# A change to a kernel

A Trainium2 kernel in Tile for eight cores. Each change is traced through the code before it is run; then its result is given, and at the end why.

## The inputs

From the reference program:

~~~python
kernel_name = 'mk_decoder_preln_d1_seqx_r8_3f6fa4'
~~~

The reference program's inputs, by name, type and shape, before any split over the cores:

~~~text
x: bfloat16 [16, 256, 128]
ctx_1024: bfloat16 [16, 64, 128]
L0_attn_Wq: bfloat16 [128, 128]
L0_attn_Wk: bfloat16 [128, 128]
L0_attn_Wv: bfloat16 [128, 128]
L0_attn_Wo: bfloat16 [128, 128]
L0_attn_gamma: bfloat16 [128]
L0_attn_beta: bfloat16 [128]
L0_xattn_Wk: bfloat16 [128, 128]
L0_xattn_Wv: bfloat16 [128, 128]
L0_xattn_bv: bfloat16 [128]
L0_xattn_Wq: bfloat16 [128, 128]
L0_xattn_bq: bfloat16 [128]
L0_xattn_Wo: bfloat16 [128, 128]
L0_xattn_bo: bfloat16 [128]
L0_ffn_Wr: bfloat16 [128, 8]
L0_ffn_br: bfloat16 [8]
L0_ffn_W1: bfloat16 [8, 128, 512]
L0_ffn_b1: bfloat16 [8, 512]
L0_ffn_W2: bfloat16 [8, 512, 128]
L0_ffn_b2: bfloat16 [8, 128]
~~~

## The kernel

This version passes the check below.

~~~python
import math
from concourse import mybir
from concourse.masks import make_identity
BF = mybir.dt.bfloat16
F32 = mybir.dt.float32
ALU = mybir.AluOpType
ACT = mybir.ActivationFunctionType
AX = mybir.AxisListType
_C8 = ("core_a", "core_b", "hbm")
def input_shard_spec():
    return {"x": (_C8, None, None), "ctx_1024": (_C8, None, None)}
def kernel(tc, ins, outs):
    nc = tc.nc
    out = outs[0]
    from contextlib import ExitStack
    with ExitStack() as es:
        const = es.enter_context(tc.sbuf_pool(name="const", bufs=1))
        work = es.enter_context(tc.sbuf_pool(name="work", bufs=2))
        hp = es.enter_context(tc.sbuf_pool(name="hp", bufs=6))
        psb = es.enter_context(tc.psum_pool(name="psb", bufs=2))
        psa = es.enter_context(tc.psum_pool(name="psa", bufs=2))
        psm = es.enter_context(tc.psum_pool(name="psm", bufs=2))
        def mm(shape, dt=F32):
            return psm.tile(shape, dt, name="mm", tag="mm")
        def acc(shape, dt=F32):
            return psa.tile(shape, dt, name="acc", tag="acc")
        def vcopy(o, i):
            nc.vector.tensor_copy(o, i)
        def acopy(o, i):
            nc.scalar.copy(o, i)
        ident = const.tile([128, 128], BF, name="ident")
        make_identity(nc, ident[:])
        ones = const.tile([1, 128], BF, name="ones")
        nc.vector.memset(ones[:], 1.0)
        eps = const.tile([128, 1], F32, name="eps")
        nc.vector.memset(eps[:], 1e-5)
        vxs = [const.tile([128, 2, 16, 9], BF, name="vx%d" % b) for b in range(2)]
        xn3 = const.tile([128, 4, 128], BF, name="xn3")
        for b in range(2):
            nc.vector.memset(vxs[b][:, :, :, 8:9], 1.0)
        nc.vector.memset(xn3[:, :, 0:1], 1.0)
        vo = const.tile([128, 129], BF, name="vo")
        nc.vector.memset(vo[:, 128:129], 1.0)
        x_sb = const.tile([128, 4, 128], BF, name="x_sb")
        nc.sync.dma_start(out=x_sb[:], in_=ins["x"].rearrange("b (i p) d -> p (b i) d", p=128))
        wraw = {}
        def load_w(k, eng):
            wt = const.tile([128, 128], BF, name="raw_" + k)
            eng.dma_start(out=wt[:], in_=ins["L0_" + k][:, :])
            wraw[k] = wt
        load_w("attn_Wk", nc.scalar)
        load_w("attn_Wq", nc.sync)
        load_w("attn_Wv", nc.scalar)
        nc.scalar.preload_act_table_set("natural_log_exp_and_others")
        ctx_sb = const.tile([128, 128], BF, name="ctx_sb")
        nc.sync.dma_start(out=ctx_sb[:], in_=ins["ctx_1024"].rearrange("b s d -> (b s) d"))
        load_w("xattn_Wk", nc.sync)
        load_w("xattn_Wq", nc.sync)
        load_w("xattn_Wv", nc.sync)
        load_w("xattn_Wo", nc.sync)
        load_w("attn_Wo", nc.sync)
        def colvec(k):
            t = const.tile([128, 1], BF, name="c_" + k)
            nc.gpsimd.dma_start(out=t[:], in_=ins["L0_" + k].rearrange("(p o) -> p o", o=1))
            return t
        gam = colvec("attn_gamma")
        bet = colvec("attn_beta")
        bq = colvec("xattn_bq")
        bv = colvec("xattn_bv")
        bo = const.tile([1, 128], BF, name="bo")
        nc.gpsimd.dma_start(out=bo[:], in_=ins["L0_xattn_bo"].rearrange("(o p) -> o p", o=1))
        w1 = const.tile([128, 8, 512], BF, name="w1")
        w1r = const.tile([128, 8, 512], BF, name="w1r")
        w2 = const.tile([128, 8, 4, 128], BF, name="w2")
        wr = const.tile([128, 8], BF, name="wr")
        wrr = const.tile([128, 8], BF, name="wrr")
        b2 = const.tile([8, 128], BF, name="b2")
        nc.gpsimd.memset(w1r[0:1], 0.0)
        nc.gpsimd.memset(wrr[0:1], 0.0)
        nc.sync.dma_start(out=wr[1:128], in_=ins["L0_ffn_Wr"][1:128, :])
        nc.sync.dma_start(out=wr[0:1], in_=ins["L0_ffn_br"].rearrange("(o p) -> o p", o=1))
        nc.sync.dma_start(out=wrr[1:128], in_=ins["L0_ffn_Wr"][0:1, :].to_broadcast([127, 8]))
        nc.sync.dma_start(out=w1[0:1], in_=ins["L0_ffn_b1"].rearrange("(o e) f -> o e f", o=1))
        nc.sync.dma_start(out=b2[:], in_=ins["L0_ffn_b2"][:, :])
        for h in range(2):
            s = slice(4 * h, 4 * h + 4)
            nc.sync.dma_start(out=w1[1:128, s, :], in_=ins["L0_ffn_W1"][s, 1:128].rearrange("e d f -> d e f"))
            nc.sync.dma_start(
                out=w1r[1:128, s, :], in_=ins["L0_ffn_W1"][s, 0:1].rearrange("e d f -> d e f").to_broadcast([127, 4, 512])
            )
            nc.sync.dma_start(out=w2[:, s, :, :], in_=ins["L0_ffn_W2"][s].rearrange("e (p k) d -> p e k d", k=4))
        hm = const.tile([128, 4], F32, name="hm")
        nc.vector.tensor_reduce(hm[:], ident[:].rearrange("p (g j w) -> p j g w", g=4, j=4), axis=AX.XY, op=ALU.add)
        kdiv = const.tile([128, 8], F32, name="kdiv")
        for k in range(8):
            nc.gpsimd.memset(kdiv[:, k : k + 1], 1.0 / (k + 1))
        cmat = const.tile([128, 128], BF, name="cmat")
        nc.vector.tensor_scalar(cmat[:], ident[:], -1.0 / 128.0, None, op0=ALU.add)
        def transposed(src, pool=mm):
            p = pool([128, 128], BF)
            nc.tensor.transpose(p[:], src, ident[:])
            return p
        def wT(k, perm=False, ev=vcopy, pool=mm):
            p = transposed(wraw[k][:], pool)
            t = const.tile([128, 128], BF, name="T_" + k)
            if perm:
                ev(t[:].rearrange("p (h d) -> p h d", h=16), p[:].rearrange("p (d h) -> p h d", h=16))
            else:
                ev(t[:], p[:])
            return t
        def stats(src, name):
            st = work.tile([128, 2, 6], F32, name="st_" + name)
            mv = work.tile([128, 2, 2], F32, name="mv_" + name)
            rs = work.tile([128, 2], F32, name="rs_" + name)
            for i in range(2):
                nc.vector.bn_stats(st[:, i, :], src(i))
                nc.vector.bn_aggr(mv[:, i, :], st[:, i, :])
            nc.scalar.activation(rs[:], mv[:, :, 1], ACT.Ln, bias=eps[:])
            nc.scalar.activation(rs[:], rs[:], ACT.Exp, scale=-0.5)
            return mv, rs
        def apply_ln(dst, src, mv, rs, i):
            nc.vector.tensor_scalar(dst, src, mv[:, i, 0:1], rs[:, i : i + 1], op0=ALU.subtract, op1=ALU.mult)
        def to_T(srcs, name, ev=vcopy):
            dst = work.tile([128, 256], BF, name="T_" + name)
            p = mm([128, 256], BF)
            for i in range(2):
                nc.tensor.transpose(p[:, i * 128 : (i + 1) * 128], srcs(i), ident[:])
            ev(dst[:], p[:])
            return dst
        W = {}
        kTs, qms = {}, {}
        def ln1(b):
            xn1 = work.tile([128, 2, 128], BF, name="xn1")
            mv, rs = stats(lambda i: x_sb[:, 2 * b + i, :], "x1")
            for i in range(2):
                apply_ln(xn1[:, i, :], x_sb[:, 2 * b + i, :], mv, rs, i)
            return to_T(lambda i: xn1[:, i, :], "x1")
        def qkv_proj(b, xT):
            kT = work.tile([128, 256], BF, name="kT")
            qm = work.tile([128, 4, 256], BF, name="qm")
            pk = mm([128, 256])
            nc.tensor.matmul(pk[:], lhsT=W["kT"][:], rhs=xT[:], start=True, stop=True)
            pq = mm([128, 256])
            nc.tensor.matmul(pq[:], lhsT=W["qT"][:], rhs=xT[:], start=True, stop=True)
            vcopy(kT[:], pk[:])
            nc.scalar.activation(qm[:, 0, :], pq[:], ACT.Copy, scale=hm[:, 0:1])
            for j in range(1, 4):
                nc.vector.tensor_scalar(qm[:, j, :], pq[:], hm[:, j : j + 1], None, op0=ALU.mult)
            pv = acc([128, 2, 128])
            for t in range(2):
                nc.tensor.matmul(pv[:, t, :], lhsT=xT[:, t * 128 : (t + 1) * 128], rhs=W["vT"][:], start=True, stop=True)
            vcopy(vxs[b][:, :, :, 0:8], pv[:].rearrange("p t (h d) -> p t h d", d=8))
            kTs[b], qms[b] = kT, qm
        def attn(b):
            kT, qm, vx = kTs[b], qms[b], vxs[b]
            pv = acc([128, 2, 16, 9])
            for hpair in range(8):
                jj, gg = hpair // 2, (hpair % 2) * 2
                sc = psb.tile([128, 2, 512], F32, name="big", tag="big")
                for u in range(2):
                    r = slice(32 * (gg + u), 32 * (gg + u) + 32)
                    nc.tensor.matmul(sc[:, u, 0:128], lhsT=kT[r, 128:256], rhs=qm[r, jj, 128:256], start=True, stop=True)
                    nc.tensor.matmul(sc[:, u, 128:384], lhsT=kT[r, 0:128], rhs=qm[r, jj, 0:256], start=True, stop=True)
                pt = hp.tile([128, 2, 384], BF, name="pt", tag="pt", bufs=12)
                nc.scalar.activation(pt[:], sc[:, :, 0:384], ACT.Exp, scale=1.0 / math.sqrt(8.0))
                dg = pt[:, :, 0:256].rearrange("p u (c t) -> p u c t", c=2)
                nc.gpsimd.affine_select(
                    out=dg, in_=dg, pattern=[[0, 2], [0, 2], [1, 128]], compare_op=ALU.is_ge,
                    fill=0.0, base=0, channel_multiplier=-1,
                )
                for u in range(2):
                    h = 4 * (gg + u) + jj
                    nc.tensor.matmul(pv[:, 0, h, :], lhsT=pt[:, u, 128:256], rhs=vx[:, 0, h, :], start=True, stop=True)
                    nc.tensor.matmul(pv[:, 1, h, :], lhsT=pt[:, u, 256:384], rhs=vx[:, 0, h, :], start=True, stop=False)
                    nc.tensor.matmul(pv[:, 1, h, :], lhsT=pt[:, u, 0:128], rhs=vx[:, 1, h, :], start=False, stop=True)
            rsum = work.tile([128, 2, 16, 1], F32, name="rsum")
            qkv = work.tile([128, 2, 128], BF, name="qkv")
            nc.vector.reciprocal(rsum[:], pv[:, :, :, 8:9])
            nc.vector.tensor_tensor(
                qkv[:].rearrange("p i (h d) -> p i h d", d=8), pv[:, :, :, 0:8], rsum[:].to_broadcast([128, 2, 16, 8]), op=ALU.mult
            )
            return qkv
        sc2 = 1.0 / math.sqrt(128.0)
        def chain(b, qkv):
            qT = to_T(lambda i: qkv[:, i, :], "q")
            mv, rs = stats(lambda i: qkv[:, i, :], "q")
            x2 = work.tile([128, 2, 128], F32, name="x2")
            p = mm([128, 2, 128])
            for i in range(2):
                nc.tensor.matmul(p[:, i, :], lhsT=qT[:, i * 128 : (i + 1) * 128], rhs=W["wc"][:], start=True, stop=True)
            for i in range(2):
                nc.vector.scalar_tensor_tensor(
                    x2[:, i, :], p[:, i, :], rs[:, i : i + 1], W["xb"][:, 2 * b + i, :], op0=ALU.mult, op1=ALU.add
                )
            mv, rs = stats(lambda i: x2[:, i, :], "x2")
            xn2 = work.tile([128, 2, 128], BF, name="xn2")
            for i in range(2):
                apply_ln(xn2[:, i, :], x2[:, i, :], mv, rs, i)
            xn2T = to_T(lambda i: xn2[:, i, :], "x2")
            r = slice(b * 64, b * 64 + 64)
            p = mm([128, 256])
            nc.tensor.matmul(p[r, :], lhsT=W["A"][:, r], rhs=xn2T[:], start=True, stop=True)
            px = work.tile([128, 256], BF, name="px")
            nc.scalar.activation(px[r, :], p[r, :], ACT.Exp, scale=sc2, bias=W["cb"][r, :])
            x3 = work.tile([128, 2, 128], F32, name="x3")
            pv = acc([128, 2, 129])
            for i in range(2):
                nc.tensor.matmul(pv[:, i, :], lhsT=px[r, i * 128 : (i + 1) * 128], rhs=vo[r, :], start=True, stop=True)
            rx = work.tile([128, 2, 1], F32, name="rx")
            nc.vector.reciprocal(rx[:], pv[:, :, 128:129])
            for i in range(2):
                nc.vector.scalar_tensor_tensor(x3[:, i, :], pv[:, i, 0:128], rx[:, i, :], x2[:, i, :], op0=ALU.mult, op1=ALU.add)
            mv, rs = stats(lambda i: x3[:, i, :], "x3")
            for i in range(2):
                nc.vector.tensor_scalar(
                    xn3[:, 2 * b + i, 1:128], x3[:, i, 1:128], mv[:, i, 0:1], rs[:, i : i + 1], op0=ALU.subtract, op1=ALU.mult
                )
            xn3T = to_T(lambda i: xn3[:, 2 * b + i, :], "x3")
            return x3, xn3T
        def gates(b, xn3T, eng):
            pr = mm([128, 2, 8])
            for i in range(2):
                nc.tensor.matmul(pr[:, i, :], lhsT=xn3T[:, i * 128 : (i + 1) * 128], rhs=wr[:], start=True, stop=True)
            sh = [128, 2, 8]
            z = work.tile(sh, F32, name="z")
            nc.vector.tensor_scalar(z[:], pr[:], 0.5, None, op0=ALU.mult)
            zs = work.tile(sh, F32, name="zs")
            for i in range(2):
                nc.vector.max(zs[:, i, :], z[:, i, :])
            ca = work.tile([128, 2, 2, 16], F32, name="ca")
            cb2 = work.tile([128, 2, 2, 16], F32, name="cb2")
            nc.gpsimd.memset(ca[:], 0.0)
            nc.gpsimd.memset(cb2[:], 0.0)
            zc = work.tile(sh, F32, name="zc")
            zo = work.tile(sh, F32, name="zo")
            eng.tensor_tensor(zc[:], zs[:], zs[:, :, 0:1].to_broadcast(sh), op=ALU.subtract)
            eng.tensor_tensor(zo[:], z[:], zs[:, :, 0:1].to_broadcast(sh), op=ALU.subtract)
            eng.tensor_copy(ca[:, 0, :, 8:16], zc[:])
            eng.tensor_tensor(ca[:, 1, :, 8:16], zc[:], zc[:], op=ALU.mult)
            src, dst = ca, cb2
            for s in (1, 2, 4):
                eng.tensor_tensor(dst[:, :, :, 8:16], src[:, :, :, 8:16], src[:, :, :, 8 - s : 16 - s], op=ALU.add)
                src, dst = dst, src
            kd = kdiv[:].rearrange("p (o k) -> p o k", o=1).to_broadcast(sh)
            mean = work.tile(sh, F32, name="mean")
            dl = work.tile(sh, F32, name="dl")
            m2 = work.tile(sh, F32, name="m2")
            eng.tensor_tensor(mean[:], src[:, 0, :, 8:16], kd, op=ALU.mult)
            eng.tensor_scalar(dl[:], src[:, 1, :, 8:16], -1.0, None, op0=ALU.add)
            eng.tensor_tensor(dl[:], dl[:], kd, op=ALU.mult)
            eng.tensor_tensor(m2[:], mean[:], mean[:], op=ALU.mult)
            eng.tensor_tensor(dl[:], m2[:], dl[:], op=ALU.subtract)
            eng.tensor_scalar(dl[:], dl[:], 1e-18, None, op0=ALU.max)
            nc.scalar.activation(dl[:], dl[:], ACT.Ln)
            nc.scalar.activation(dl[:], dl[:], ACT.Exp, scale=0.5)
            tau = work.tile(sh, F32, name="tau")
            eng.tensor_tensor(tau[:], mean[:], dl[:], op=ALU.subtract)
            sup = work.tile([128, 2, 9], F32, name="sup")
            nc.gpsimd.memset(sup[:], 0.0)
            nc.vector.tensor_tensor(sup[:, :, 0:8], tau[:], zc[:], op=ALU.is_le)
            eng.tensor_tensor(m2[:], sup[:, :, 0:8], sup[:, :, 1:9], op=ALU.subtract)
            eng.tensor_tensor(m2[:], m2[:], tau[:], op=ALU.mult)
            ts = work.tile([128, 2, 1], F32, name="ts")
            nc.vector.tensor_reduce(ts[:, :, 0], m2[:], axis=AX.X, op=ALU.add)
            eng.tensor_tensor(zo[:], zo[:], ts[:].to_broadcast(sh), op=ALU.subtract)
            eng.tensor_scalar(zo[:], zo[:], 0.0, None, op0=ALU.max)
            eng.tensor_tensor(zo[:], zo[:], zo[:], op=ALU.mult)
            nc.vector.tensor_reduce(ts[:, :, 0], zo[:], axis=AX.X, op=ALU.add)
            nc.vector.reciprocal(ts[:], ts[:])
            g = work.tile(sh, F32, name="g")
            eng.tensor_tensor(zo[:], zo[:], ts[:].to_broadcast(sh), op=ALU.mult)
            eng.tensor_scalar(g[:], zo[:], 1e-9, None, op0=ALU.is_gt)
            eng.tensor_tensor(g[:], g[:], zo[:], op=ALU.mult)
            gb = work.tile(sh, BF, name="gb")
            eng.tensor_copy(gb[:], g[:])
            pg = mm([8, 256], BF)
            for i in range(2):
                nc.tensor.transpose(pg[:, i * 128 : (i + 1) * 128], gb[:, i, :], ident[:])
            gT = work.tile([8, 256], BF, name="gT")
            vcopy(gT[:], pg[:])
            return g, gT
        def ffn(b, x3, xn3T, g, gT, on_dve):
            ygs = []
            y = None
            part = work.tile([128, 2, 128], F32, name="part")
            for e in range(8):
                ph = psb.tile([128, 4, 256], F32, name="big", tag="big")
                for k in range(4):
                    nc.tensor.matmul(ph[:, k, :], lhsT=w1[:, e, k::4], rhs=xn3T[:], start=True, stop=True)
                ht = hp.tile([128, 4, 256], BF, name="ht", tag="ht", bufs=6)
                if e in on_dve:
                    nc.vector.tensor_scalar(ht[:], ph[:], 0.0, None, op0=ALU.max)
                else:
                    nc.scalar.activation(ht[:], ph[:], ACT.Relu)
                if e % 2 == 0:
                    y = acc([128, 2, 2, 128])
                for i in range(2):
                    for k in range(4):
                        nc.tensor.matmul(
                            y[:, e % 2, i, :], lhsT=ht[:, k, i * 128 : (i + 1) * 128], rhs=w2[:, e, k, :], start=(k == 0), stop=(k == 3)
                        )
                if e % 2 == 1:
                    yg = hp.tile([128, 2, 2, 128], BF, name="yg", tag="yg", bufs=4)
                    gv = g[:, :, e - 1 : e + 1].rearrange("p i e -> p e i").unsqueeze(3).to_broadcast([128, 2, 2, 128])
                    nc.vector.tensor_tensor(yg[:], y[:], gv, op=ALU.mult)
                    ygs.append(yg)
                if e == 5:
                    p = mm([128, 2, 128])
                    for i in range(2):
                        nc.tensor.matmul(p[:, i, :], lhsT=gT[:, i * 128 : (i + 1) * 128], rhs=b2[:], start=True, stop=False)
                        for n in range(6):
                            nc.tensor.matmul(p[:, i, :], lhsT=ident[:], rhs=ygs[n // 2][:, n % 2, i, :], start=False, stop=(n == 5))
                    nc.vector.tensor_tensor(part[:], p[:], x3[:], op=ALU.add)
            ob = work.tile([128, 256], BF, name="ob")
            p = mm([128, 256])
            for n in range(2):
                nc.tensor.matmul(
                    p[:], lhsT=ident[:], rhs=ygs[3][:, n].rearrange("p i d -> p (i d)"), start=(n == 0), stop=(n == 1)
                )
            nc.vector.tensor_tensor(ob[:], p[:], part[:].rearrange("p i d -> p (i d)"), op=ALU.add)
            return ob
        W["kT"] = wT("attn_Wk", ev=acopy)
        W["qT"] = wT("attn_Wq", ev=acopy)
        xT0 = ln1(0)
        W["vT"] = wT("attn_Wv", perm=True)
        qkv_proj(0, xT0)
        xT1 = ln1(1)
        qkv0 = attn(0)
        qkv_proj(1, xT1)
        woT_f = const.tile([128, 128], BF, name="woT_f")
        woT = const.tile([128, 128], BF, name="woT")
        p = transposed(wraw["attn_Wo"][:])
        vcopy(woT_f[:], p[:])
        nc.vector.tensor_scalar(woT[:], p[:], gam[:], None, op0=ALU.mult)
        p = mm([128, 128])
        nc.tensor.matmul(p[:], lhsT=cmat[:], rhs=woT[:], start=True, stop=True)
        W["wc"] = const.tile([128, 128], BF, name="wc")
        vcopy(W["wc"][:], p[:])
        betb = const.tile([128, 128], BF, name="betb")
        nc.gpsimd.tensor_copy(betb[:], bet[:].to_broadcast([128, 128]))
        p = mm([128, 128])
        nc.tensor.matmul(p[:], lhsT=betb[:], rhs=woT_f[:], start=True, stop=True)
        W["xb"] = const.tile([128, 4, 128], F32, name="xb")
        nc.vector.tensor_tensor(W["xb"][:], p[:].unsqueeze(1).to_broadcast([128, 4, 128]), x_sb[:], op=ALU.add)
        wk2T = wT("xattn_Wk")
        wv2T = wT("xattn_Wv")
        wo2T = wT("xattn_Wo")
        p = transposed(ctx_sb[:])
        ctxT = const.tile([128, 128], BF, name="ctxT")
        vcopy(ctxT[:], p[:])
        p = mm([128, 128])
        nc.tensor.matmul(p[:], lhsT=wk2T[:], rhs=ctxT[:], start=True, stop=True)
        kpT = const.tile([128, 128], BF, name="kpT")
        vcopy(kpT[:], p[:])
        p = mm([128, 128])
        nc.tensor.matmul(p[:], lhsT=wraw["xattn_Wq"][:], rhs=kpT[:], start=True, stop=True)
        W["A"] = const.tile([128, 128], BF, name="A")
        vcopy(W["A"][:], p[:])
        p = mm([128, 1])
        nc.tensor.matmul(p[:], lhsT=kpT[:], rhs=bq[:], start=True, stop=True)
        W["cb"] = const.tile([128, 1], F32, name="cb")
        nc.vector.tensor_scalar(W["cb"][:], p[:], sc2, None, op0=ALU.mult)
        p = mm([128, 128])
        nc.tensor.matmul(p[:], lhsT=wv2T[:], rhs=ctxT[:], start=True, stop=True)
        vT2 = const.tile([128, 128], BF, name="vT2")
        nc.vector.tensor_scalar(vT2[:], p[:], bv[:], None, op0=ALU.add)
        p = mm([128, 128])
        nc.tensor.matmul(p[:], lhsT=vT2[:], rhs=wo2T[:], start=True, stop=False)
        nc.tensor.matmul(p[:], lhsT=ones[:], rhs=bo[:], start=False, stop=True)
        vcopy(vo[:, 0:128], p[:])
        x3_0, xn3T_0 = chain(0, qkv0)
        qkv1 = attn(1)
        x3_1, xn3T_1 = chain(1, qkv1)
        nc.vector.tensor_tensor(wr[:], wr[:], wrr[:], op=ALU.subtract)
        for e in range(8):
            nc.vector.tensor_tensor(w1[:, e, :], w1[:, e, :], w1r[:, e, :], op=ALU.subtract)
        every = const.tile([128, 8, 2, 256], BF, name="every")
        with tc.collective(replica_groups=[list(range(8))], shared_outs=[every[:]], sems=2) as cc:
            for b in range(2):
                x3, xn3T = (x3_0, xn3T_0) if b == 0 else (x3_1, xn3T_1)
                g, gT = gates(b, xn3T, nc.gpsimd if b == 0 else nc.vector)
                ob = ffn(b, x3, xn3T, g, gT, (2, 5) if b == 0 else (1, 3, 6))
                cc.remote_dma_broadcast_einops(every[:, :, b, :], ob[:], remote_sem=cc.sems[b], repeat="R p f -> S p R f")
                cc.wait_inc(cc.sems[b], 16, acquire=[every[:]])
                for i in range(2):
                    (nc.sync if i == 0 else nc.scalar).dma_start(
                        out=out.rearrange("(r b) (i p) d -> b i p r d", r=8, p=128)[b, i],
                        in_=every[:, :, b, i * 128 : (i + 1) * 128],
                    )
~~~

## The check

Each version is built for the chip and then run in the instruction-level simulator with its race detector on. The run must end, and the outputs must be finite and agree with the reference within bounds. A version can fail by a data race, a semaphore race, a deadlock, NaN or inf, wrong values, a read of memory that it has not written, or a refusal by the build. The simulator fills memory that was never written with NaN and refuses most reads of bytes that still belong to an earlier tile. Tile gives a tile its slot at its first write; tiles of one tag take their slots in the order in which the code first writes them, while other ready work may be reordered; a deadlock over slots is found when the kernel is built. The race detector takes semaphore waits and drains, with what follows from them, as order. Queue order serves between TensorE's matmuls and transposes, except in the row-tile case below; on another engine it does not order a compute instruction's write after an earlier compute instruction's read, whatever the distance. It also counts as data races, when nothing orders them, two engines on one PSUM bank and 32-partition quadrant, reads included; two matmuls from different row tiles of one tiling mode into one bank and quadrant; and two Pool instructions in which different Q7 cores both read or both write the same 16 partitions, the cores being counted from each operand's start partition. A wait on an engine's compute instruction covers its earlier compute instructions. Most reads of SBUF or PSUM bytes last written under another tensor's name are refused, padding included.

## Change 1, to the kernel above

~~~diff
--- before.py
+++ after.py
@@ -42,7 +42,8 @@
         vo = const.tile([128, 129], BF, name="vo")
         nc.vector.memset(vo[:, 128:129], 1.0)
         x_sb = const.tile([128, 4, 128], BF, name="x_sb")
-        nc.sync.dma_start(out=x_sb[:], in_=ins["x"].rearrange("b (i p) d -> p (b i) d", p=128))
+        xv = ins["x"].rearrange("b (i p) d -> b p i d", p=128)
+        nc.sync.dma_start(out=x_sb[:, 0:2, :], in_=xv[0])
         wraw = {}
         def load_w(k, eng):
             wt = const.tile([128, 128], BF, name="raw_" + k)
@@ -51,6 +52,7 @@
         load_w("attn_Wk", nc.scalar)
         load_w("attn_Wq", nc.sync)
         load_w("attn_Wv", nc.scalar)
+        nc.sync.dma_start(out=x_sb[:, 2:4, :], in_=xv[1])
         nc.scalar.preload_act_table_set("natural_log_exp_and_others")
         ctx_sb = const.tile([128, 128], BF, name="ctx_sb")
         nc.sync.dma_start(out=ctx_sb[:], in_=ins["ctx_1024"].rearrange("b s d -> (b s) d"))
@@ -75,8 +77,8 @@
         wr = const.tile([128, 8], BF, name="wr")
         wrr = const.tile([128, 8], BF, name="wrr")
         b2 = const.tile([8, 128], BF, name="b2")
-        nc.gpsimd.memset(w1r[0:1], 0.0)
-        nc.gpsimd.memset(wrr[0:1], 0.0)
+        nc.vector.memset(w1r[0:1], 0.0)
+        nc.vector.memset(wrr[0:1], 0.0)
         nc.sync.dma_start(out=wr[1:128], in_=ins["L0_ffn_Wr"][1:128, :])
         nc.sync.dma_start(out=wr[0:1], in_=ins["L0_ffn_br"].rearrange("(o p) -> o p", o=1))
         nc.sync.dma_start(out=wrr[1:128], in_=ins["L0_ffn_Wr"][0:1, :].to_broadcast([127, 8]))
@@ -94,6 +96,9 @@
         kdiv = const.tile([128, 8], F32, name="kdiv")
         for k in range(8):
             nc.gpsimd.memset(kdiv[:, k : k + 1], 1.0 / (k + 1))
+        smask = const.tile([128, 32], F32, name="smask")
+        nc.gpsimd.memset(smask[:], 1.0)
+        nc.gpsimd.memset(smask[:, 0::8], 0.0)
         cmat = const.tile([128, 128], BF, name="cmat")
         nc.vector.tensor_scalar(cmat[:], ident[:], -1.0 / 128.0, None, op0=ALU.add)
         def transposed(src, pool=mm):
@@ -115,8 +120,11 @@
             for i in range(2):
                 nc.vector.bn_stats(st[:, i, :], src(i))
                 nc.vector.bn_aggr(mv[:, i, :], st[:, i, :])
-            nc.scalar.activation(rs[:], mv[:, :, 1], ACT.Ln, bias=eps[:])
-            nc.scalar.activation(rs[:], rs[:], ACT.Exp, scale=-0.5)
+            if name == "x1":
+                nc.scalar.activation(rs[:], mv[:, :, 1], ACT.Ln, bias=eps[:])
+                nc.scalar.activation(rs[:], rs[:], ACT.Exp, scale=-0.5)
+            else:
+                nc.gpsimd.tensor_scalar(rs[:], mv[:, :, 1], 1e-5, -0.5, op0=ALU.add, op1=ALU.pow)
             return mv, rs
         def apply_ln(dst, src, mv, rs, i):
             nc.vector.tensor_scalar(dst, src, mv[:, i, 0:1], rs[:, i : i + 1], op0=ALU.subtract, op1=ALU.mult)
@@ -143,18 +151,22 @@
             pq = mm([128, 256])
             nc.tensor.matmul(pq[:], lhsT=W["qT"][:], rhs=xT[:], start=True, stop=True)
             vcopy(kT[:], pk[:])
-            nc.scalar.activation(qm[:, 0, :], pq[:], ACT.Copy, scale=hm[:, 0:1])
-            for j in range(1, 4):
+            if b == 0:
+                nc.scalar.activation(qm[:, 0, :], pq[:], ACT.Copy, scale=hm[:, 0:1])
+            for j in range(1 if b == 0 else 0, 4):
                 nc.vector.tensor_scalar(qm[:, j, :], pq[:], hm[:, j : j + 1], None, op0=ALU.mult)
             pv = acc([128, 2, 128])
             for t in range(2):
                 nc.tensor.matmul(pv[:, t, :], lhsT=xT[:, t * 128 : (t + 1) * 128], rhs=W["vT"][:], start=True, stop=True)
             vcopy(vxs[b][:, :, :, 0:8], pv[:].rearrange("p t (h d) -> p t h d", d=8))
             kTs[b], qms[b] = kT, qm
-        def attn(b):
+        def attn(b, hooks=()):
             kT, qm, vx = kTs[b], qms[b], vxs[b]
             pv = acc([128, 2, 16, 9])
+            hooks = list(hooks)
             for hpair in range(8):
+                if hpair and hooks:
+                    hooks.pop(0)()
                 jj, gg = hpair // 2, (hpair % 2) * 2
                 sc = psb.tile([128, 2, 512], F32, name="big", tag="big")
                 for u in range(2):
@@ -173,6 +185,7 @@
                     nc.tensor.matmul(pv[:, 0, h, :], lhsT=pt[:, u, 128:256], rhs=vx[:, 0, h, :], start=True, stop=True)
                     nc.tensor.matmul(pv[:, 1, h, :], lhsT=pt[:, u, 256:384], rhs=vx[:, 0, h, :], start=True, stop=False)
                     nc.tensor.matmul(pv[:, 1, h, :], lhsT=pt[:, u, 0:128], rhs=vx[:, 1, h, :], start=False, stop=True)
+            assert not hooks
             rsum = work.tile([128, 2, 16, 1], F32, name="rsum")
             qkv = work.tile([128, 2, 128], BF, name="qkv")
             nc.vector.reciprocal(rsum[:], pv[:, :, :, 8:9])
@@ -217,62 +230,52 @@
                 )
             xn3T = to_T(lambda i: xn3[:, 2 * b + i, :], "x3")
             return x3, xn3T
-        def gates(b, xn3T, eng):
+        def gates(b, xn3T):
             pr = mm([128, 2, 8])
             for i in range(2):
                 nc.tensor.matmul(pr[:, i, :], lhsT=xn3T[:, i * 128 : (i + 1) * 128], rhs=wr[:], start=True, stop=True)
             sh = [128, 2, 8]
-            z = work.tile(sh, F32, name="z")
-            nc.vector.tensor_scalar(z[:], pr[:], 0.5, None, op0=ALU.mult)
+            v = nc.vector
             zs = work.tile(sh, F32, name="zs")
             for i in range(2):
-                nc.vector.max(zs[:, i, :], z[:, i, :])
-            ca = work.tile([128, 2, 2, 16], F32, name="ca")
-            cb2 = work.tile([128, 2, 2, 16], F32, name="cb2")
-            nc.gpsimd.memset(ca[:], 0.0)
-            nc.gpsimd.memset(cb2[:], 0.0)
-            zc = work.tile(sh, F32, name="zc")
+                v.max(zs[:, i, :], pr[:, i, :])
+            cz = work.tile([128, 2, 2, 8], F32, name="cz")
+            cs = work.tile([128, 2, 2, 8], F32, name="cs")
             zo = work.tile(sh, F32, name="zo")
-            eng.tensor_tensor(zc[:], zs[:], zs[:, :, 0:1].to_broadcast(sh), op=ALU.subtract)
-            eng.tensor_tensor(zo[:], z[:], zs[:, :, 0:1].to_broadcast(sh), op=ALU.subtract)
-            eng.tensor_copy(ca[:, 0, :, 8:16], zc[:])
-            eng.tensor_tensor(ca[:, 1, :, 8:16], zc[:], zc[:], op=ALU.mult)
-            src, dst = ca, cb2
-            for s in (1, 2, 4):
-                eng.tensor_tensor(dst[:, :, :, 8:16], src[:, :, :, 8:16], src[:, :, :, 8 - s : 16 - s], op=ALU.add)
-                src, dst = dst, src
+            top = zs[:, :, 0:1].to_broadcast(sh)
+            v.tensor_tensor(cz[:, 0], zs[:], top, op=ALU.subtract)
+            v.tensor_tensor(cz[:, 1], cz[:, 0], cz[:, 0], op=ALU.mult)
+            v.tensor_tensor(zo[:], pr[:], top, op=ALU.subtract)
+            v.tensor_tensor_scan(
+                cs[:].rearrange("p q i k -> p (q i k)"), smask[:], cz[:].rearrange("p q i k -> p (q i k)"), 0.0, op0=ALU.mult, op1=ALU.add
+            )
             kd = kdiv[:].rearrange("p (o k) -> p o k", o=1).to_broadcast(sh)
             mean = work.tile(sh, F32, name="mean")
+            dk = work.tile(sh, F32, name="dk")
             dl = work.tile(sh, F32, name="dl")
-            m2 = work.tile(sh, F32, name="m2")
-            eng.tensor_tensor(mean[:], src[:, 0, :, 8:16], kd, op=ALU.mult)
-            eng.tensor_scalar(dl[:], src[:, 1, :, 8:16], -1.0, None, op0=ALU.add)
-            eng.tensor_tensor(dl[:], dl[:], kd, op=ALU.mult)
-            eng.tensor_tensor(m2[:], mean[:], mean[:], op=ALU.mult)
-            eng.tensor_tensor(dl[:], m2[:], dl[:], op=ALU.subtract)
-            eng.tensor_scalar(dl[:], dl[:], 1e-18, None, op0=ALU.max)
+            v.tensor_tensor(mean[:], cs[:, 0], kd, op=ALU.mult)
+            v.scalar_tensor_tensor(dk[:], cs[:, 1], -4.0, kd, op0=ALU.add, op1=ALU.mult)
+            v.tensor_tensor(dl[:], mean[:], mean[:], op=ALU.mult)
+            v.tensor_tensor(dl[:], dl[:], dk[:], op=ALU.subtract)
+            v.tensor_scalar(dl[:], dl[:], 1e-18, None, op0=ALU.max)
             nc.scalar.activation(dl[:], dl[:], ACT.Ln)
             nc.scalar.activation(dl[:], dl[:], ACT.Exp, scale=0.5)
             tau = work.tile(sh, F32, name="tau")
-            eng.tensor_tensor(tau[:], mean[:], dl[:], op=ALU.subtract)
-            sup = work.tile([128, 2, 9], F32, name="sup")
-            nc.gpsimd.memset(sup[:], 0.0)
-            nc.vector.tensor_tensor(sup[:, :, 0:8], tau[:], zc[:], op=ALU.is_le)
-            eng.tensor_tensor(m2[:], sup[:, :, 0:8], sup[:, :, 1:9], op=ALU.subtract)
-            eng.tensor_tensor(m2[:], m2[:], tau[:], op=ALU.mult)
+            sup = work.tile(sh, F32, name="sup")
             ts = work.tile([128, 2, 1], F32, name="ts")
-            nc.vector.tensor_reduce(ts[:, :, 0], m2[:], axis=AX.X, op=ALU.add)
-            eng.tensor_tensor(zo[:], zo[:], ts[:].to_broadcast(sh), op=ALU.subtract)
-            eng.tensor_scalar(zo[:], zo[:], 0.0, None, op0=ALU.max)
-            eng.tensor_tensor(zo[:], zo[:], zo[:], op=ALU.mult)
-            nc.vector.tensor_reduce(ts[:, :, 0], zo[:], axis=AX.X, op=ALU.add)
-            nc.vector.reciprocal(ts[:], ts[:])
+            v.tensor_tensor(tau[:], mean[:], dl[:], op=ALU.subtract)
+            v.tensor_tensor(sup[:], tau[:], cz[:, 0], op=ALU.is_le)
+            v.scalar_tensor_tensor(sup[:], tau[:], 4.0, sup[:], op0=ALU.add, op1=ALU.mult)
+            v.tensor_reduce(ts[:, :, 0], sup[:], axis=AX.X, op=ALU.max)
+            v.scalar_tensor_tensor(zo[:], zo[:], 4.0, ts[:].to_broadcast(sh), op0=ALU.add, op1=ALU.subtract)
+            v.scalar_tensor_tensor(zo[:], zo[:], 0.0, zo[:], op0=ALU.max, op1=ALU.mult)
+            v.tensor_reduce(ts[:, :, 0], zo[:], axis=AX.X, op=ALU.add)
+            v.reciprocal(ts[:], ts[:])
             g = work.tile(sh, F32, name="g")
-            eng.tensor_tensor(zo[:], zo[:], ts[:].to_broadcast(sh), op=ALU.mult)
-            eng.tensor_scalar(g[:], zo[:], 1e-9, None, op0=ALU.is_gt)
-            eng.tensor_tensor(g[:], g[:], zo[:], op=ALU.mult)
             gb = work.tile(sh, BF, name="gb")
-            eng.tensor_copy(gb[:], g[:])
+            v.tensor_tensor(zo[:], zo[:], ts[:].to_broadcast(sh), op=ALU.mult)
+            v.scalar_tensor_tensor(g[:], zo[:], 1e-9, zo[:], op0=ALU.is_gt, op1=ALU.mult)
+            nc.gpsimd.tensor_copy(gb[:], g[:])
             pg = mm([8, 256], BF)
             for i in range(2):
                 nc.tensor.transpose(pg[:, i * 128 : (i + 1) * 128], gb[:, i, :], ident[:])
@@ -325,65 +328,76 @@
         W["vT"] = wT("attn_Wv", perm=True)
         qkv_proj(0, xT0)
         xT1 = ln1(1)
-        qkv0 = attn(0)
-        qkv_proj(1, xT1)
-        woT_f = const.tile([128, 128], BF, name="woT_f")
-        woT = const.tile([128, 128], BF, name="woT")
-        p = transposed(wraw["attn_Wo"][:])
-        vcopy(woT_f[:], p[:])
-        nc.vector.tensor_scalar(woT[:], p[:], gam[:], None, op0=ALU.mult)
-        p = mm([128, 128])
-        nc.tensor.matmul(p[:], lhsT=cmat[:], rhs=woT[:], start=True, stop=True)
-        W["wc"] = const.tile([128, 128], BF, name="wc")
-        vcopy(W["wc"][:], p[:])
-        betb = const.tile([128, 128], BF, name="betb")
-        nc.gpsimd.tensor_copy(betb[:], bet[:].to_broadcast([128, 128]))
-        p = mm([128, 128])
-        nc.tensor.matmul(p[:], lhsT=betb[:], rhs=woT_f[:], start=True, stop=True)
-        W["xb"] = const.tile([128, 4, 128], F32, name="xb")
-        nc.vector.tensor_tensor(W["xb"][:], p[:].unsqueeze(1).to_broadcast([128, 4, 128]), x_sb[:], op=ALU.add)
-        wk2T = wT("xattn_Wk")
-        wv2T = wT("xattn_Wv")
-        wo2T = wT("xattn_Wo")
-        p = transposed(ctx_sb[:])
-        ctxT = const.tile([128, 128], BF, name="ctxT")
-        vcopy(ctxT[:], p[:])
-        p = mm([128, 128])
-        nc.tensor.matmul(p[:], lhsT=wk2T[:], rhs=ctxT[:], start=True, stop=True)
-        kpT = const.tile([128, 128], BF, name="kpT")
-        vcopy(kpT[:], p[:])
-        p = mm([128, 128])
-        nc.tensor.matmul(p[:], lhsT=wraw["xattn_Wq"][:], rhs=kpT[:], start=True, stop=True)
-        W["A"] = const.tile([128, 128], BF, name="A")
-        vcopy(W["A"][:], p[:])
-        p = mm([128, 1])
-        nc.tensor.matmul(p[:], lhsT=kpT[:], rhs=bq[:], start=True, stop=True)
-        W["cb"] = const.tile([128, 1], F32, name="cb")
-        nc.vector.tensor_scalar(W["cb"][:], p[:], sc2, None, op0=ALU.mult)
-        p = mm([128, 128])
-        nc.tensor.matmul(p[:], lhsT=wv2T[:], rhs=ctxT[:], start=True, stop=True)
-        vT2 = const.tile([128, 128], BF, name="vT2")
-        nc.vector.tensor_scalar(vT2[:], p[:], bv[:], None, op0=ALU.add)
-        p = mm([128, 128])
-        nc.tensor.matmul(p[:], lhsT=vT2[:], rhs=wo2T[:], start=True, stop=False)
-        nc.tensor.matmul(p[:], lhsT=ones[:], rhs=bo[:], start=False, stop=True)
-        vcopy(vo[:, 0:128], p[:])
+        def prep_o():
+            woT_f = const.tile([128, 128], BF, name="woT_f")
+            woT = const.tile([128, 128], BF, name="woT")
+            p = transposed(wraw["attn_Wo"][:])
+            vcopy(woT_f[:], p[:])
+            nc.vector.tensor_scalar(woT[:], p[:], gam[:], None, op0=ALU.mult)
+            p = mm([128, 128])
+            nc.tensor.matmul(p[:], lhsT=cmat[:], rhs=woT[:], start=True, stop=True)
+            W["wc"] = const.tile([128, 128], BF, name="wc")
+            vcopy(W["wc"][:], p[:])
+            betb = const.tile([128, 128], BF, name="betb")
+            nc.gpsimd.tensor_copy(betb[:], bet[:].to_broadcast([128, 128]))
+            p = mm([128, 128])
+            nc.tensor.matmul(p[:], lhsT=betb[:], rhs=woT_f[:], start=True, stop=True)
+            W["xb"] = const.tile([128, 4, 128], F32, name="xb")
+            nc.vector.tensor_tensor(W["xb"][:], p[:].unsqueeze(1).to_broadcast([128, 4, 128]), x_sb[:], op=ALU.add)
+        def prep_k():
+            W["wk2T"] = wT("xattn_Wk")
+            p = transposed(ctx_sb[:])
+            ctxT = const.tile([128, 128], BF, name="ctxT")
+            vcopy(ctxT[:], p[:])
+            W["ctxT"] = ctxT
+        def prep_v():
+            W["wv2T"] = wT("xattn_Wv")
+            W["wo2T"] = wT("xattn_Wo")
+        def prep_A():
+            p = mm([128, 128])
+            nc.tensor.matmul(p[:], lhsT=W["wk2T"][:], rhs=W["ctxT"][:], start=True, stop=True)
+            kpT = const.tile([128, 128], BF, name="kpT")
+            vcopy(kpT[:], p[:])
+            p = mm([128, 128])
+            nc.tensor.matmul(p[:], lhsT=W["wv2T"][:], rhs=W["ctxT"][:], start=True, stop=True)
+            vT2 = const.tile([128, 128], BF, name="vT2")
+            nc.vector.tensor_scalar(vT2[:], p[:], bv[:], None, op0=ALU.add)
+            W["kpT"], W["vT2"] = kpT, vT2
+        def prep_vo():
+            p = mm([128, 128])
+            nc.tensor.matmul(p[:], lhsT=wraw["xattn_Wq"][:], rhs=W["kpT"][:], start=True, stop=True)
+            W["A"] = const.tile([128, 128], BF, name="A")
+            vcopy(W["A"][:], p[:])
+            p = mm([128, 1])
+            nc.tensor.matmul(p[:], lhsT=W["kpT"][:], rhs=bq[:], start=True, stop=True)
+            W["cb"] = const.tile([128, 1], F32, name="cb")
+            nc.vector.tensor_scalar(W["cb"][:], p[:], sc2, None, op0=ALU.mult)
+            p = mm([128, 128])
+            nc.tensor.matmul(p[:], lhsT=W["vT2"][:], rhs=wo2T_(), start=True, stop=False)
+            nc.tensor.matmul(p[:], lhsT=ones[:], rhs=bo[:], start=False, stop=True)
+            vcopy(vo[:, 0:128], p[:])
+        def wo2T_():
+            return W["wo2T"][:]
+        qkv0 = attn(0, [lambda: qkv_proj(1, xT1), prep_o, prep_k, prep_v, prep_A, prep_vo])
+        def fold_w1(es):
+            for e in es:
+                nc.vector.tensor_tensor(w1[:, e, :], w1[:, e, :], w1r[:, e, :], op=ALU.subtract)
         x3_0, xn3T_0 = chain(0, qkv0)
-        qkv1 = attn(1)
+        nc.vector.tensor_tensor(wr[:], wr[:], wrr[:], op=ALU.subtract)
+        gates0 = gates(0, xn3T_0)
+        qkv1 = attn(1, [lambda: fold_w1((0, 1)), lambda: fold_w1((2, 3)), lambda: fold_w1((4, 5)), lambda: fold_w1((6, 7))])
         x3_1, xn3T_1 = chain(1, qkv1)
-        nc.vector.tensor_tensor(wr[:], wr[:], wrr[:], op=ALU.subtract)
-        for e in range(8):
-            nc.vector.tensor_tensor(w1[:, e, :], w1[:, e, :], w1r[:, e, :], op=ALU.subtract)
+        gates1 = gates(1, xn3T_1)
         every = const.tile([128, 8, 2, 256], BF, name="every")
         with tc.collective(replica_groups=[list(range(8))], shared_outs=[every[:]], sems=2) as cc:
             for b in range(2):
                 x3, xn3T = (x3_0, xn3T_0) if b == 0 else (x3_1, xn3T_1)
-                g, gT = gates(b, xn3T, nc.gpsimd if b == 0 else nc.vector)
-                ob = ffn(b, x3, xn3T, g, gT, (2, 5) if b == 0 else (1, 3, 6))
+                g, gT = gates0 if b == 0 else gates1
+                ob = ffn(b, x3, xn3T, g, gT, () if b == 0 else (1, 3, 5, 7))
                 cc.remote_dma_broadcast_einops(every[:, :, b, :], ob[:], remote_sem=cc.sems[b], repeat="R p f -> S p R f")
                 cc.wait_inc(cc.sems[b], 16, acquire=[every[:]])
                 for i in range(2):
-                    (nc.sync if i == 0 else nc.scalar).dma_start(
+                    nc.sync.dma_start(
                         out=out.rearrange("(r b) (i p) d -> b i p r d", r=8, p=128)[b, i],
                         in_=every[:, :, b, i * 128 : (i + 1) * 128],
                     )
~~~

### Trace

1. The diff, in its order.
 - `x_sb` is loaded by two sync DMAs, slots 0:2 and 2:4.
 - The `w1r[0:1]` and `wrr[0:1]` memsets move from Pool to Vector.
 - A new constant `smask` [128, 32] is added, with two Pool memsets.
 - `stats` uses a Pool `tensor_scalar` with `pow`, except for "x1".
 - `qkv_proj(1)` writes all four `qm` slices on Vector.
 - `attn` takes hooks.
 - `gates` is rewritten on Vector, without the 0.5 scale and with a scan.
 - The prep code becomes closures called within `attn(0)`; the `w1` folds move into `attn(1)`; `wr` is folded before `gates(0)`; both gates calls leave the collective.
 - The `on_dve` sets change, and both output DMAs are issued from sync.

2. `x_sb`. The view "b p i d" indexed at 0 has shape [128, 2, 128], the shape of `x_sb[:, 0:2, :]`. The old index order (b i) put batch b at 2b+i, so batch 1 lies at 2:4. `ln1(0)` reads 0 and 1, `ln1(1)` reads 2 and 3, and `W["xb"]` reads all four. The two DMAs together cover the tile, and Tile makes each reader wait for its writer.

3. Moved memsets. `w1r[0:1]` touches partition 0; the DMAs write 1:128. `fold_w1` reads all 128 partitions, and each has a writer under that name. The same holds for `wrr`.

4. `smask`. The first memset fills 32 columns with 1.0, and the second writes columns 0, 8, 16, 24 with 0.0. Could the two run out of order? Both start at partition 0, so each Q7 core overwrites only its own 16 partitions. Tile records the write-after-write and makes the second wait for the first. All 32 columns are written before the scan.

5. `stats` on Pool. `nc.gpsimd.tensor_scalar(rs[:], mv[:, :, 1], 1e-5, -0.5, op0=ALU.add, op1=ALU.pow)` has SBUF operands only, so the rule that GpSimd cannot reach PSUM is kept. Variances are non-negative, so the base is at least 1e-5 and the power is finite. The value is (var + eps)^-0.5, as Ln and Exp gave. The legality of `pow` on Pool is something the Trainium skill does not say; nothing printed forbids it, and some risk stays with this operand. `rs` and `mv` have two slots per name and two calls each.

6. `qm`. For b = 1 the loop runs j = 0, 1, 2, 3, with `hm[:, j:j+1]`; for b = 0 ScalarE writes slice 0 and Vector 1 to 3. All four slices are written. Each instruction has one PSUM input, `pq`.

7. Hooks. In `attn(0)` there are 6 hooks and chances at hpair 1 to 7, so the list is empty by hpair 6. In `attn(1)` there are 4 hooks, empty after hpair 4. Both asserts hold. `kT, qm, vx` are bound before the first hook, so `qkv_proj(1)` setting `kTs[1]` does not disturb batch 0.

8. Names across hooks. `prep_k` sets `wk2T` and `ctxT`; `prep_v` sets `wv2T` and `wo2T`; `prep_A` reads three of these and sets `kpT` and `vT2`; `prep_vo` reads them. `wo2T_` is defined after `prep_vo` in the text but before `attn(0, ...)` is called. `chain(0)` follows, so `W["wc"]`, `W["xb"]`, `W["A"]`, `W["cb"]` and `vo` exist. The math in the closures is unchanged.

9. Slots in PSUM. Could `acc` run out? In first-write order: `qkv_proj(0)`'s `pv`, `attn(0)`'s `pv`, `qkv_proj(1)`'s `pv`, then `chain(0)`'s. The third needs the first released, and its reader `vcopy` is independent of attention. The fourth needs a slot freed by `qkv_proj(1)`'s copy or by `attn(0)`'s end, both earlier. `mm` tiles are at most two live: `pk` with `pq` in the projection, then single tiles. In `gates`, `pr` is last read by the `zo` subtract, before `pg`. `big` is used only by `sc` during attention. No cycle.

10. Does a hook matmul disturb the open group in `attn`'s `pv`? The pair with `start=True, stop=False` and then `start=False` is issued inside one trip, and hook matmuls write other tiles, whose banks are other ones. `first_mm` clears only its own bank, per the Trainium skill's PSUM page. Closed.

11. `gates` values. Without 0.5, sorted values `cz[:,0]` are twice the old `zc`, squares four times. The scan computes state·mask + value; columns 0, 8, 16, 24 have mask 0, so each of the four segments of 8 restarts: prefix sums of 1, 2, …, 8 terms, as the three shifted adds gave. `mean` doubles; `dk` = (S − 4)/k is four times the old; `dl` is four times; its root doubles; `tau` doubles. The comparison with `cz[:,0]` is scale-free.

12. Is the maximum the same threshold? The old code took tau at the last supported k. For sorted entries, adding an element above the current tau raises tau, so within the support tau is non-decreasing and its maximum is at the last one. At k = 1 tau = 0 − sqrt(4) = −2, so tau + 4 = 2 is positive and beats the zeros of unsupported positions. Then (zo + 4) − (tau + 4) = zo − tau; max(·,0) times itself gives the square; the factor 4 goes in the normalisation. The `4.0` offset costs about 2^-22, far under bf16.

13. Operands there. `v.max` reads eight PSUM floats per row; `zo` takes one PSUM and one SBUF input; every later Vector instruction is SBUF. All tensors start at partition 0, so no two inputs start in different quadrants. The sum is at least the top term, 4, so the reciprocal is finite. `gb` is a Pool copy from SBUF. `cs`, `dk`, `sup`, `ts` are written in full before being read.

14. Order of folds. `wr` is folded once, before `gates(0)`, and both calls read the folded one. `fold_w1` covers e = 0 to 7 once each, before any `ffn`. Work tags `x3`, `T_x3`, `g` and `gT` have two slots for two batches, all alive until `ffn`: two fit.

15. Collective. The `remote_dma_broadcast_einops` and `wait_inc` lines are unchanged; both stores come after the acquire and read disjoint columns, now from one queue. `on_dve` only picks the engine of the Relu, with the same values.

16. Forecast. No certain fault is met. The riskiest new accesses are the Pool `pow`, which stays in SBUF with a positive base, and the scan, closed by `nc.gpsimd.memset(smask[:, 0::8], 0.0)`. A pass is expected, with a build refusal the main remaining doubt.

Verdict before the run: it passes the check (chance of passing: 85 in 100).

### Result

The version was refused by the build.

~~~text
AssertionError: tensor_scalar on nc.gpsimd: op0=add and op1=pow must each be one of bypass, add, subtract, mult, max, min, is_equal, is_gt, is_ge, is_le, is_lt, the Pool engine's TENSOR_SCALAR op set (neuron-cc: NCC_IXCG966 "Instruction engine check failed (Pool)"; a bit-vector op pair is a Vector-engine-only form there, NCC_IBIR766). not_equal and the bit-vector ops run on nc.vector.tensor_scalar; divide, pow, mod and abs_max on neither engine's tensor_scalar
~~~

## Trying a fix

The build refuses a `tensor_scalar` on `nc.gpsimd` with op0=add and op1=pow: `pow` is outside the listed Pool op set, and the message puts it on neither engine's `tensor_scalar`. The one such line is the new `else` arm of `stats`, with `1e-5` and `-0.5`. The names "x1" avoid it; the first call that reaches it is `stats(lambda i: qkv[:, i, :], "q")` in `chain(0, qkv0)`. Step 5 left this legality open as a risk. Positive variances and SBUF operands do not help, and moving the line to Vector would meet the same rule. A repair has to supply (var + eps)^-0.5 by legal instructions. The `Ln` and `Exp` pair kept for "x1" does so, so it serves every name. No other `pow` is printed.

~~~diff
--- before.py
+++ after.py
@@ -121,9 +121,6 @@
                 nc.vector.bn_stats(st[:, i, :], src(i))
                 nc.vector.bn_aggr(mv[:, i, :], st[:, i, :])
-            if name == "x1":
-                nc.scalar.activation(rs[:], mv[:, :, 1], ACT.Ln, bias=eps[:])
-                nc.scalar.activation(rs[:], rs[:], ACT.Exp, scale=-0.5)
-            else:
-                nc.gpsimd.tensor_scalar(rs[:], mv[:, :, 1], 1e-5, -0.5, op0=ALU.add, op1=ALU.pow)
+            nc.scalar.activation(rs[:], mv[:, :, 1], ACT.Ln, bias=eps[:])
+            nc.scalar.activation(rs[:], rs[:], ACT.Exp, scale=-0.5)
             return mv, rs
         def apply_ln(dst, src, mv, rs, i):
~~~

No `pow` remains, and the restored pair ran in the passing kernel for "q", "x2" and "x3" with the same tiles and values. It adds no tile and no PSUM access. The refusal came before `gates`, so the scan over `smask`, the fused `scalar_tensor_tensor` lines and the hooks inside `attn` have not been tried. Their operands, slots and arithmetic look sound, so a second hidden fault is possible but not likely. Chance of passing: 87 in 100.

The patched version passed the check.

The pass confirms the cause and shows that no second fault stood behind it. The forecast's "have not been tried" is too wide: `attn(0)` and its six hooks were traced before the refusal, though not scheduled or simulated. The patch cures the fault for the check; it was not run on a chip. It gives up moving the inverse root off ScalarE in `stats` for "q", "x2" and "x3", and keeps the rest.

## Why change 1 failed

Each operation of a `tensor_scalar` has to be in the set of the engine that issues it, and one that is outside refuses the whole instruction. The rule comes from the build's assertion. Before the change, `stats` took the inverse root by two ScalarE activations for every name, and every Pool `tensor_scalar` in `gates` used only operations of the set.

On a chip. The build refuses this version, so no program exists and nothing reaches a chip.

The trace in hindsight. Step 5 went wrong. It checked memory and the sign of the base, then wrote "nothing printed forbids it, and some risk stays with this operand". It left the legality of the operation on that engine open, and step 16 still forecast a pass. The printed code gave a warning: every other `tensor_scalar` uses add, subtract, mult, max or a comparison, the passing kernel reaches the inverse root only through `ACT.Ln` and `ACT.Exp`, and this line was the sole use of `ALU.pow`. The exact set is known only to someone who knows the checker. The patched version returns to the two activations.

Step 13 also gives a false reason: the sum is not "at least the top term, 4". With eight equal entries the mean is 0, `dk` is -0.5, `dl` becomes about 0.707 and `tau` about -0.707, so the top term is 0.5. Eight such terms give 4. The sum is about 4 by construction, so the reciprocal is finite all the same. The step's "every later Vector instruction is SBUF" is false as well: `vcopy(gT[:], pg[:])` reads PSUM, as its only tensor input, so no harm follows.

To carry over. When a change adds a `tensor_scalar`, gives it a new operation or moves it to another engine, test both `op0` and `op1` against the set that the issuing engine accepts for that instruction; `pow` is outside it on Pool and on Vector, and the patched version takes the inverse root by `Ln` and `Exp` on ScalarE instead.
